# Wide-and-deep recommender: embedding lookups, three-layer network, summed sigmoid output

A Trainium2 kernel in raw Bass, and a series of changes to it. Each change is traced through the code, then its result is given.

The gpsimd queue gathers embedding rows into `emb`, while a few table-0 chunks are fetched row by row from the sync and scalar queues and table 12 is picked by one-hot matmuls into `pick_bank`. The tensor engine walks 46 parts: `turn_part` transposes two tiles into one of two `turn` banks, and `sum_part` multiplies the copied transpose by `w1` into the `first_layer` banks. The scalar engine copies each `turn` bank to an `emb_t` slot, and the vector engine adds it into `emb_sum`. The tail treats the two late tables, 23 and 24, chunk by chunk, applies the second and third layers, and forms each chunk's output in a `total` bank that `squash` reads. All order between engines comes from counting semaphores such as `turned`, `copied`, `added`, `used` and the `late_` family.

## The inputs

The reference program's inputs, by name, type and shape:

~~~text
r_numerical: float32 [512, 13]
r_cat_features: int32 [26, 512]
L0_rec_tables: float32 [26, 6250, 128]
L0_rec_w_wide: float32 [13, 1]
L0_rec_b_wide: float32 [1]
L0_rec_W1: float32 [3341, 256]
L0_rec_b1: float32 [256]
L0_rec_W2: float32 [256, 128]
L0_rec_b2: float32 [128]
L0_rec_W3: float32 [128, 1]
L0_rec_b3: float32 [1]
~~~

## The kernel

This version passes the check below.

~~~python
from contextlib import ExitStack
import concourse.bass as bass
from concourse import mybir
F32 = mybir.dt.float32
I32 = mybir.dt.int32
U8 = mybir.dt.uint8
ALU = mybir.AluOpType
ACT = mybir.ActivationFunctionType
P = 128
LATE_TABLES = (23, 24)
LATE = len(LATE_TABLES)
SLOTS = 6
BY_SYNC = [(0, 2), (0, 3)]
BY_SCALAR = [(0, 1)]
REGS = 32
ROWS_A_STEP = 4
PICK_TABLE = 12
PICK_RING = 6
PICK_PIECE = 4
W1_CUTS = [0, 2, 8, 17, 26]
def build(nc, num, cat, tables, w_wide, b_wide, W1, b1, W2, b2, W3, b3, out):
    B, NUM = num.shape
    T, V, D = tables.shape
    H1, H2 = W2.shape
    CH = B // P
    KH = H1 // P
    K0 = NUM + 1
    BODY = T - LATE
    TILES = LATE * CH
    ROW = D * 4
    PER = V // P
    REST = V - PER * P
    BLOCKS = PER + 1
    HALF = CH // 2
    HW = HALF * P
    PIECES = PER // PICK_PIECE + 1
    assert 0 < REST <= P and PER % PICK_PIECE == 0
    assert LATE == 2 and B == CH * P and D == P and H2 == P and KH == 2 and T * CH <= P and W1_CUTS[-1] == T
    assert all(t == 0 for t, c in BY_SYNC + BY_SCALAR)
    OTHERS = [t for t in range(1, T) if t not in LATE_TABLES and t != PICK_TABLE]
    PARTS = [(t, q) for t in OTHERS[:-4] for q in range(2)] + [(0, 0)]
    PARTS += [(t, q) for t in OTHERS[-4:-1] for q in range(2)] + [(0, 1)]
    PARTS += [(t, q) for t in OTHERS[-1:] for q in range(2)]
    LAST = len(PARTS)
    assert HALF == 2 and LAST == (BODY - 1) * 2 and PARTS[0][1] == 0 and PARTS[1][1] == 1
    PICK_PARTS = (2, LAST - 8)
    PICK_END = LAST - 7
    def tiles(i):
        t, q = PARTS[i]
        return [(t, q + 2 * j) for j in range(HALF)]
    def blocks(i):
        lo, hi = PICK_PARTS
        return range((i - lo) * BLOCKS // (hi - lo), (i + 1 - lo) * BLOCKS // (hi - lo)) if lo <= i < hi else range(0)
    def rows_apart(t, c):
        return (t, c) in BY_SYNC + BY_SCALAR
    BODY_TILES = [(0, 0)] + [tile for i in range(LAST) for tile in tiles(i) if tile != (0, 0) and not rows_apart(*tile)]
    assert BODY_TILES[1] == (1, 0)
    def part_of(t, c):
        return PARTS.index((t, c % 2))
    def by_pool(i):
        return sum(not rows_apart(t, c) for t, c in tiles(i))
    rows = tables.rearrange("t v d -> (t v) d")
    row_bytes = tables.bitcast(U8).rearrange("t v d -> t (v d)")
    ctx = ExitStack()
    with ctx:
        def sb(name, shape, dt=F32):
            return ctx.enter_context(nc.sbuf_tensor(name, shape, dt))
        def bank(name):
            return ctx.enter_context(nc.psum_tensor(name, [P, 512], F32))
        def sem(name):
            return ctx.enter_context(nc.semaphore(name))
        def chunk(c):
            return slice(c * P, (c + 1) * P)
        def late_turn(n):
            return turn[(LAST + n) % 2][:, 0:P]
        def first_half(k, q):
            return first_layer[k][q][:, 0:HW]
        def first_chunk(k, c):
            return first_layer[k][c % 2][:, chunk(c // 2)]
        def second_chunk(c):
            return first_layer[0][c % 2][:, HW + c // 2 * P:HW + (c // 2 + 1) * P]
        def total_of(c):
            return total[c % 2][:, 0:D]
        def by_halves(ap):
            return ap.rearrange("x (j q p) -> x q j p", j=HALF, q=2)
        def sum_chunk(c):
            return emb_sum[:, c % 2, chunk(c // 2)]
        first_cat = sb("first_cat", [P, 1], I32)
        next_cat = sb("next_cat", [P, 1], I32)
        next_lim = sb("next_lim", [P, 1])
        next_neg = sb("next_neg", [P, 1])
        next_sum = sb("next_sum", [P, 1])
        next_row = sb("next_row", [P, 1], I32)
        first_lim = sb("first_lim", [P, 1])
        first_neg = sb("first_neg", [P, 1])
        first_row = sb("first_row", [P, 1], I32)
        cat_sb = sb("cat_sb", [T * CH, P], I32)
        cat_lim = sb("cat_lim", [T * CH, P])
        cat_neg = sb("cat_neg", [T * CH, P])
        cat_row = sb("cat_row", [T * CH, P])
        cat_byte = sb("cat_byte", [T * CH, P], I32)
        base = sb("base", [P, T, CH], I32)
        row_idx = sb("row_idx", [P, T * CH], I32)
        ident = sb("ident", [P, P])
        w1 = sb("w1", [P, T, H1])
        w1_num = sb("w1_num", [NUM, H1])
        vec_rows = sb("vec_rows", [KH + 2, P])
        vec_cols = sb("vec_cols", [P, KH + 2])
        b1_col, b2_col, w3_col = vec_cols[:, 0:KH], vec_cols[:, KH:KH + 1], vec_cols[:, KH + 1:KH + 2]
        ones = sb("ones", [P, D])
        w3_wide = sb("w3_wide", [P, D])
        w_wide_sb = sb("w_wide_sb", [K0, 1])
        w2 = sb("w2", [P, KH, H2])
        b3_sb = sb("b3_sb", [P, 1])
        table_warm = sb("table_warm", [1, 1])
        num_sb = sb("num_sb", [P, CH, K0])
        num_t = sb("num_t", [K0, B])
        wide = sb("wide", [P, CH])
        emb = sb("emb", [P, T, CH, D])
        emb_t = sb("emb_t", [P, SLOTS, HW])
        emb_sum = sb("emb_sum", [P, 2, HW])
        late_t = sb("late_t", [P, TILES, P])
        h1 = sb("h1", [P, KH, B])
        h2 = sb("h2", [H2, B])
        y = sb("y", [P, CH, D])
        block_rows = sb("block_rows", [P, BLOCKS, D])
        pick_cat = sb("pick_cat", [P, B], I32)
        pick_lim = sb("pick_lim", [P, B])
        pick_neg = sb("pick_neg", [P, B])
        row_int = sb("row_int", [P, BLOCKS], I32)
        row_no = sb("row_no", [P, BLOCKS])
        hot = sb("hot", [P, PICK_RING, B])
        pick_t = sb("pick_t", [P, B])
        first_layer = [[bank(f"first_layer{k}_{q}") for q in range(2)] for k in range(KH)]
        turn = [bank(f"turn{i}") for i in range(2)]
        total = [bank(f"total{i}") for i in range(2)]
        idx_bank, num_bank = total
        pick_bank, pick_row = total
        wide_cols, vec_place = total[0][:, 0:CH], total[0][:, CH:CH + KH + 2]
        first_loaded = sem("first_loaded")
        next_loaded = sem("next_loaded")
        cat_loaded = sem("cat_loaded")
        num_loaded = sem("num_loaded")
        w1_num_loaded = sem("w1_num_loaded")
        small_loaded = sem("small_loaded")
        w1_loaded = [sem(f"w1_loaded{i}") for i in range(len(W1_CUTS) - 1)]
        ident_steps = sem("ident_steps")
        base_ready = sem("base_ready")
        ones_ready = sem("ones_ready")
        vecs_ready = sem("vecs_ready")
        w3_ready = sem("w3_ready")
        first_steps = sem("first_steps")
        next_steps = sem("next_steps")
        cat_steps = sem("cat_steps")
        index_turned = sem("index_turned")
        rows_ready = sem("rows_ready")
        bytes_ready = sem("bytes_ready")
        fetched = {tile: sem(f"fetched{tile[0]}_{tile[1]}") for tile in BY_SYNC + BY_SCALAR}
        pick_cat_loaded = sem("pick_cat_loaded")
        blocks_loaded = [sem(f"blocks_loaded{i}") for i in range(PIECES)]
        row_int_ready = sem("row_int_ready")
        row_no_ready = sem("row_no_ready")
        pick_steps = sem("pick_steps")
        hot_ready = sem("hot_ready")
        hot_used = sem("hot_used")
        pick_copied = sem("pick_copied")
        pick_added = sem("pick_added")
        num_turned = sem("num_turned")
        num_copied = sem("num_copied")
        wide_done = sem("wide_done")
        vecs_turned = sem("vecs_turned")
        wide_ready = sem("wide_ready")
        gathered = [sem(f"gathered{t}_{q}") for t, q in PARTS]
        turned = sem("turned")
        copied = sem("copied")
        added = sem("added")
        used = sem("used")
        late_gathered = [sem(f"late_gathered{n}") for n in range(TILES)]
        late_turned = sem("late_turned")
        late_copied = sem("late_copied")
        late_added = sem("late_added")
        h1_low_done = sem("h1_low_done")
        h1_high_done = sem("h1_high_done")
        h1_low_ready = sem("h1_low_ready")
        h1_high_ready = sem("h1_high_ready")
        h2_done = sem("h2_done")
        h2_ready = sem("h2_ready")
        final_done = sem("final_done")
        y_ready = sem("y_ready")
        stored = sem("stored")
        SMALL = 7
        def load_piece(eng, i):
            lo, hi = i * PICK_PIECE, (i + 1) * PICK_PIECE
            if hi <= PER:
                eng.dma_start(block_rows[:, lo:hi, :],
                              tables[PICK_TABLE, 0:PER * P, :].rearrange("(p j) d -> p j d", j=PER)[:, lo:hi, :]
                              ).then_inc(blocks_loaded[i], 16)
            else:
                eng.dma_start(block_rows[0:REST, PER, :], tables[PICK_TABLE, PER * P:V, :]).then_inc(blocks_loaded[i], 16)
        def load_places(eng, t, c, lo):
            regs = [eng.alloc_register(f"at{c}_{lo + i}") for i in range(REGS)]
            eng.load(regs, cat_byte[t * CH + c:t * CH + c + 1, lo:lo + REGS])
            return regs
        def fetch_row(eng, reg, t, c, b):
            at = eng.snap(reg, donate=True, min_val=0, max_val=(V - 1) * ROW)
            eng.dma_start(emb[b:b + 1, t, c, :].bitcast(U8), row_bytes[t:t + 1, bass.ds(at, ROW)]
                          ).then_inc(fetched[t, c], 16)
        block = ctx.enter_context(nc.Block())
        @block.sync
        def _(sp):
            with nc.allow_non_contiguous_dma(reason="one index for each partition"):
                sp.dma_start(first_cat[:, :], cat[0:1, 0:P].rearrange("a p -> p a")).then_inc(first_loaded, 16)
                sp.dma_start(next_cat[:, :], cat[1:2, 0:P].rearrange("a p -> p a")).then_inc(next_loaded, 16)
            for i, loaded in enumerate(w1_loaded):
                lo, hi = W1_CUTS[i], W1_CUTS[i + 1]
                sp.dma_start(w1[:, lo:hi, :], W1[NUM + lo * D:NUM + hi * D, :].rearrange("(t d) n -> d t n", d=D)
                             ).then_inc(loaded, 16)
            sp.wait_ge(bytes_ready, 1)
            for t, c in BY_SYNC:
                for lo in range(0, P, REGS):
                    regs = load_places(sp, t, c, lo)
                    for i in range(REGS):
                        fetch_row(sp, regs[i], t, c, lo + i)
                    del regs
            sp.wait_ge(late_gathered[TILES - 1], 16)
            for c in range(CH):
                sp.wait_ge(y_ready, c + 1)
                sp.dma_start(out[chunk(c), :], y[:, c, :]).then_inc(stored, 16)
            sp.wait_ge(stored, 16 * CH)
        @block.gpsimd
        def _(gp):
            nc.gpsimd.memset(ident[:, :], 0.0).then_inc(ident_steps, 1)
            gp.wait_ge(ident_steps, 1)
            nc.gpsimd.affine_select(out=ident[:, :], in_=ident[:, :], compare_op=ALU.not_equal, fill=1.0,
                                    base=0, pattern=[[-1, P]], channel_multiplier=1).then_inc(ident_steps, 1)
            nc.gpsimd.iota(base[:, :, :], pattern=[[V, T], [0, CH]], base=0,
                           channel_multiplier=0).then_inc(base_ready, 1)
            nc.gpsimd.iota(row_int[:, 0:PER], pattern=[[1, PER]], base=0, channel_multiplier=PER
                           ).then_inc(row_int_ready, 1)
            nc.gpsimd.iota(row_int[:, PER:BLOCKS], pattern=[[1, 1]], base=PER * P, channel_multiplier=1
                           ).then_inc(row_int_ready, 1)
            def gather(t, c, index, landed):
                nc.gpsimd.indirect_dma_start(emb[:, t, c, :], None, rows, bass.IndirectOffsetOnAxis(ap=index, axis=0)
                                             ).then_inc(landed, 16)
            def column(t, c):
                return row_idx[:, t * CH + c:t * CH + c + 1]
            gp.wait_ge(first_steps, 3)
            gather(0, 0, first_row[:, :], gathered[part_of(0, 0)])
            gp.wait_ge(next_steps, 4)
            gather(1, 0, next_row[:, :], gathered[part_of(1, 0)])
            gp.wait_ge(rows_ready, 1)
            for t, c in BODY_TILES[2:]:
                gather(t, c, column(t, c), gathered[part_of(t, c)])
            for n in range(TILES):
                c, g = divmod(n, LATE)
                gather(LATE_TABLES[g], c, column(LATE_TABLES[g], c), late_gathered[n])
        @block.tensor
        def _(pe):
            pe.wait_ge(ident_steps, 2)
            pe.wait_ge(cat_steps, 3)
            nc.tensor.transpose(idx_bank[:, 0:T * CH], cat_row[:, :],
                                ident[0:T * CH, 0:T * CH]).then_inc(index_turned, 1)
            pe.wait_ge(num_loaded, 16)
            pe.wait_ge(ones_ready, 1)
            for c in range(CH):
                mm = nc.tensor.transpose(num_bank[0:K0, chunk(c)], num_sb[:, c, :], ident[:, :])
            mm.then_inc(num_turned, 1)
            pe.wait_ge(num_copied, 1)
            pe.wait_ge(w1_num_loaded, 16)
            for q in range(2):
                cols = by_halves(num_t[0:NUM, :])[:, q, :, :]
                for k in range(KH):
                    nc.tensor.matmul(first_half(k, q), w1_num[:, chunk(k)], cols, start=True, stop=True)
            def turn_part(i):
                if by_pool(i):
                    pe.wait_ge(gathered[i], 16 * by_pool(i))
                if i >= 2:
                    pe.wait_ge(added, i - 1)
                for j, (t, c) in enumerate(tiles(i)):
                    if (t, c) in fetched:
                        pe.wait_ge(fetched[t, c], 16 * P)
                    mm = nc.tensor.transpose(turn[i % 2][:, chunk(j)], emb[:, t, c, :], ident[:, :])
                mm.then_inc(turned, 1)
            def wait_w1(t, seen=set()):
                part = max(i for i, lo in enumerate(W1_CUTS) if lo <= t)
                if part not in seen:
                    pe.wait_ge(w1_loaded[part], 16)
                    seen.add(part)
            def sum_part(i):
                t, q = PARTS[i]
                wait_w1(t)
                pe.wait_ge(copied, i + 1)
                for k in range(KH):
                    mm = nc.tensor.matmul(first_half(k, q), w1[:, t, chunk(k)], emb_t[:, i % SLOTS, :],
                                          start=False, stop=False, skip_group_check=True)
                mm.then_inc(used, 1)
            def pick_block(j):
                if j == 0:
                    pe.wait_ge(vecs_ready, 1)
                if j % PICK_PIECE == 0:
                    pe.wait_ge(blocks_loaded[j // PICK_PIECE], 16)
                pe.wait_ge(hot_ready, j + 1)
                n = P if j < PER else REST
                mm = nc.tensor.matmul(pick_bank[:, :], block_rows[0:n, j, :], hot[0:n, j % PICK_RING, :],
                                      start=(j == 0), stop=(j == PER))
                mm.then_inc(hot_used, 1)
            def sum_picked():
                pe.wait_ge(pick_copied, 1)
                wait_w1(PICK_TABLE)
                for q in range(2):
                    for k in range(KH):
                        nc.tensor.matmul(first_half(k, q), w1[:, PICK_TABLE, chunk(k)], by_halves(pick_t[:, :])[:, q, :, :],
                                         start=False, stop=False, skip_group_check=True)
            def small_products():
                pe.wait_ge(small_loaded, 16 * SMALL)
                for c in range(CH):
                    mm = nc.tensor.matmul(wide_cols[:, c:c + 1], num_t[:, chunk(c)], w_wide_sb[:, :],
                                          start=True, stop=True)
                mm.then_inc(wide_done, 1)
                nc.tensor.transpose(vec_place, vec_rows[:, :],
                                    ident[0:KH + 2, 0:KH + 2]).then_inc(vecs_turned, 1)
            turn_part(0)
            for i in range(LAST):
                if i + 1 < LAST:
                    turn_part(i + 1)
                for j in blocks(i):
                    pick_block(j)
                if i + 1 < LAST:
                    sum_part(i)
                if i == PICK_PARTS[0] - 1:
                    small_products()
                if i == PICK_END:
                    sum_picked()
            def turn_tile(n):
                c, g = divmod(n, LATE)
                pe.wait_ge(late_gathered[n], 16)
                if n < 2:
                    pe.wait_ge(added, LAST - 1 + n)
                else:
                    pe.wait_ge(late_added, n - 1)
                nc.tensor.transpose(late_turn(n), emb[:, LATE_TABLES[g], c, :], ident[:, :]
                                    ).then_inc(late_turned, 1)
            def sum_tile(n):
                c, g = divmod(n, LATE)
                pe.wait_ge(late_copied, n + 1)
                if c >= 2:
                    pe.wait_ge(h2_ready, c - 1)
                for k, done in enumerate([h1_low_done, h1_high_done]):
                    mm = nc.tensor.matmul(first_chunk(k, c), w1[:, LATE_TABLES[g], chunk(k)], late_t[:, n, :],
                                          start=False, stop=False, skip_group_check=True)
                    if g == LATE - 1:
                        mm.then_inc(done, 1)
            def begin_total(c):
                pe.wait_ge(late_added, (c + 1) * LATE)
                if c >= 2:
                    pe.wait_ge(y_ready, c - 1)
                nc.tensor.matmul(total_of(c), sum_chunk(c), ident[:, :], start=True, stop=False, skip_group_check=True)
            def layer2(c):
                for k, ready in enumerate([h1_low_ready, h1_high_ready]):
                    pe.wait_ge(ready, c + 1)
                    mm = nc.tensor.matmul(second_chunk(c), w2[:, k, :], h1[:, k, chunk(c)],
                                          start=False, stop=False, skip_group_check=True)
                mm.then_inc(h2_done, 1)
            def layer3(c):
                pe.wait_ge(h2_ready, c + 1)
                if c == 0:
                    pe.wait_ge(w3_ready, 1)
                nc.tensor.matmul(total_of(c), h2[:, chunk(c)], w3_wide[:, :],
                                 start=False, stop=True, skip_group_check=True).then_inc(final_done, 1)
            for c in range(CH):
                n = c * LATE
                turn_tile(n)
                if c == 0:
                    sum_part(LAST - 1)
                else:
                    sum_tile(n - 1)
                if c >= 2:
                    layer3(c - 2)
                sum_tile(n)
                turn_tile(n + 1)
                if c >= 1:
                    layer2(c - 1)
                if 1 <= c < CH - 1:
                    begin_total(c - 1)
            sum_tile(TILES - 1)
            begin_total(CH - 2)
            layer3(CH - 2)
            layer2(CH - 1)
            begin_total(CH - 1)
            layer3(CH - 1)
        @block.vector
        def _(dve):
            nc.vector.memset(num_sb[:, :, NUM:K0], 1.0).then_inc(ones_ready, 1)
            nc.vector.memset(ones[:, :], 1.0).then_inc(ones_ready, 1)
            dve.wait_ge(first_loaded, 16)
            nc.vector.tensor_scalar(first_lim[:, :], first_cat[:, :], float(-V), float(V - 1), ALU.max, ALU.min
                                    ).then_inc(first_steps, 1)
            nc.vector.tensor_scalar(first_neg[:, :], first_cat[:, :], 0.0, float(V), ALU.is_lt, ALU.mult
                                    ).then_inc(first_steps, 1)
            dve.wait_ge(first_steps, 2)
            nc.vector.tensor_tensor(first_row[:, :], first_neg[:, :], first_lim[:, :], ALU.add
                                    ).then_inc(first_steps, 1)
            dve.wait_ge(cat_loaded, 16)
            nc.vector.tensor_scalar(cat_lim[:, :], cat_sb[:, :], float(-V), float(V - 1), ALU.max, ALU.min
                                    ).then_inc(cat_steps, 1)
            nc.vector.tensor_scalar(cat_neg[:, :], cat_sb[:, :], 0.0, float(V), ALU.is_lt, ALU.mult
                                    ).then_inc(cat_steps, 1)
            dve.wait_ge(next_loaded, 16)
            nc.vector.tensor_scalar(next_lim[:, :], next_cat[:, :], float(-V), float(V - 1), ALU.max, ALU.min
                                    ).then_inc(next_steps, 1)
            nc.vector.tensor_scalar(next_neg[:, :], next_cat[:, :], 0.0, float(V), ALU.is_lt, ALU.mult
                                    ).then_inc(next_steps, 1)
            dve.wait_ge(cat_steps, 2)
            nc.vector.tensor_tensor(cat_row[:, :], cat_neg[:, :], cat_lim[:, :], ALU.add).then_inc(cat_steps, 1)
            dve.wait_ge(next_steps, 2)
            nc.vector.tensor_tensor(next_sum[:, :], next_neg[:, :], next_lim[:, :], ALU.add).then_inc(next_steps, 1)
            dve.wait_ge(next_steps, 3)
            nc.vector.tensor_scalar(next_row[:, :], next_sum[:, :], float(V), None, ALU.add).then_inc(next_steps, 1)
            dve.wait_ge(base_ready, 1)
            dve.wait_ge(index_turned, 1)
            nc.vector.tensor_tensor(row_idx[:, :], idx_bank[:, 0:T * CH], base[:, :, :].rearrange("p t c -> p (t c)"),
                                    ALU.add).then_inc(rows_ready, 1)
            nc.vector.tensor_scalar(cat_byte[:, :], cat_row[:, :], float(ROW), None, ALU.mult).then_inc(bytes_ready, 1)
            dve.wait_ge(num_turned, 1)
            nc.vector.tensor_copy(num_t[:, :], num_bank[0:K0, :]).then_inc(num_copied, 1)
            dve.wait_ge(row_int_ready, 2)
            nc.vector.tensor_copy(row_no[:, :], row_int[:, :]).then_inc(row_no_ready, 1)
            dve.wait_ge(pick_cat_loaded, 16)
            nc.vector.tensor_scalar(pick_lim[:, :], pick_cat[:, :], float(-V), float(V - 1), ALU.max, ALU.min
                                    ).then_inc(pick_steps, 1)
            dve.wait_ge(pick_steps, 1)
            nc.vector.tensor_scalar(pick_neg[:, :], pick_lim[:, :], 0.0, float(V), ALU.is_lt, ALU.mult
                                    ).then_inc(pick_steps, 1)
            dve.wait_ge(pick_steps, 2)
            nc.vector.tensor_tensor(pick_row[:, :], pick_neg[:, :], pick_lim[:, :], ALU.add).then_inc(pick_steps, 1)
            dve.wait_ge(pick_steps, 3)
            dve.wait_ge(row_no_ready, 1)
            def hot_block(j):
                if j >= PICK_RING:
                    dve.wait_ge(hot_used, j - PICK_RING + 1)
                nc.vector.tensor_scalar(hot[:, j % PICK_RING, :], pick_row[:, :], row_no[:, j:j + 1], None, ALU.is_equal
                                        ).then_inc(hot_ready, 1)
            def small_steps():
                dve.wait_ge(wide_done, 1)
                dve.wait_ge(vecs_turned, 1)
                dve.wait_ge(small_loaded, 16 * SMALL)
                nc.vector.tensor_scalar(wide[:, :], wide_cols, 0.0, b3_sb[:, 0:1], ALU.max, ALU.add
                                        ).then_inc(wide_ready, 1)
                nc.vector.tensor_copy(vec_cols[:, :], vec_place).then_inc(vecs_ready, 1)
                dve.wait_ge(vecs_ready, 1)
                dve.wait_ge(ones_ready, 2)
                nc.vector.tensor_scalar(w3_wide[:, :], ones[:, :], w3_col, None, ALU.mult).then_inc(w3_ready, 1)
            for j in blocks(PICK_PARTS[0]):
                hot_block(j)
            for i, (_, q) in enumerate(PARTS):
                dve.wait_ge(copied, i + 1)
                if i < 2:
                    nc.vector.tensor_copy(emb_sum[:, q, :], turn[i][:, 0:HW]).then_inc(added, 1)
                else:
                    dve.wait_ge(added, i)
                    if i > PICK_END:
                        dve.wait_ge(pick_added, 2)
                    nc.vector.tensor_tensor(emb_sum[:, q, :], turn[i % 2][:, 0:HW], emb_sum[:, q, :], ALU.add
                                            ).then_inc(added, 1)
                if i == PICK_PARTS[0] - 1:
                    small_steps()
                if i >= PICK_PARTS[0]:
                    for j in blocks(i + 1):
                        hot_block(j)
                if i == PICK_END:
                    dve.wait_ge(pick_copied, 1)
                    dve.wait_ge(added, i + 1)
                    for q in range(2):
                        sums = emb_sum[:, q, :].rearrange("d (j p) -> d j p", j=HALF)
                        nc.vector.tensor_tensor(sums, by_halves(pick_bank[:, :])[:, q, :, :], sums, ALU.add
                                                ).then_inc(pick_added, 1)
            def relu_h1_high(c):
                dve.wait_ge(h1_high_done, c + 1)
                nc.vector.tensor_scalar(h1[:, 1, chunk(c)], first_chunk(1, c), b1_col[:, 1:2], 0.0,
                                        ALU.add, ALU.max).then_inc(h1_high_ready, 1)
            def relu_h2(c):
                dve.wait_ge(h2_done, c + 1)
                nc.vector.tensor_scalar(h2[:, chunk(c)], second_chunk(c), b2_col, 0.0, ALU.add, ALU.max
                                        ).then_inc(h2_ready, 1)
            def add_tile(n):
                c, g = divmod(n, LATE)
                dve.wait_ge(late_copied, n + 1)
                if n == 0:
                    dve.wait_ge(added, LAST)
                else:
                    dve.wait_ge(late_added, n)
                nc.vector.tensor_tensor(sum_chunk(c), late_turn(n), sum_chunk(c), ALU.add).then_inc(late_added, 1)
            for c in range(CH):
                add_tile(c * LATE)
                if c >= 1:
                    relu_h1_high(c - 1)
                add_tile(c * LATE + 1)
                if c >= 1:
                    relu_h2(c - 1)
            relu_h1_high(CH - 1)
            relu_h2(CH - 1)
        @block.scalar
        def _(act):
            act.dma_start(cat_sb[:, :], cat.rearrange("t (c p) -> (t c) p", p=P)).then_inc(cat_loaded, 16)
            act.wait_ge(ones_ready, 1)
            act.dma_start(num_sb[:, :, 0:NUM], num.rearrange("(c p) k -> p c k", p=P)).then_inc(num_loaded, 16)
            act.dma_start(w1_num[:, :], W1[0:NUM, :]).then_inc(w1_num_loaded, 16)
            act.dma_start(w_wide_sb[0:NUM, :], w_wide).then_inc(small_loaded, 16)
            act.dma_start(w_wide_sb[NUM:K0, :], b_wide.unsqueeze(0)).then_inc(small_loaded, 16)
            act.dma_start(b3_sb[:, :], b3.partition_broadcast(P)).then_inc(small_loaded, 16)
            act.dma_start(vec_rows[0:KH, :], b1.rearrange("(k p) -> k p", p=P)).then_inc(small_loaded, 16)
            act.dma_start(vec_rows[KH:KH + 1, :], b2.unsqueeze(0)).then_inc(small_loaded, 16)
            act.dma_start(vec_rows[KH + 1:KH + 2, :], W3.rearrange("p a -> a p")).then_inc(small_loaded, 16)
            act.dma_start(w2[:, :, :], W2.rearrange("(k p) n -> p k n", p=P)).then_inc(small_loaded, 16)
            act.dma_start(pick_cat[:, :], cat[PICK_TABLE, :].partition_broadcast(P)).then_inc(pick_cat_loaded, 16)
            act.wait_ge(ident_steps, 2)
            nc.scalar.activation(table_warm[:, :], ident[0:1, 0:1], ACT.Sigmoid)
            act.wait_ge(bytes_ready, 1)
            places = [(t, c, b) for t, c in BY_SCALAR for b in range(P)]
            regs = []
            for i in range(LAST):
                act.wait_ge(turned, i + 1)
                if i >= SLOTS:
                    act.wait_ge(used, i - SLOTS + 1)
                nc.scalar.copy(emb_t[:, i % SLOTS, :], turn[i % 2][:, 0:HW]).then_inc(copied, 1)
                if i == PICK_PARTS[1] - 1:
                    act.wait_ge(hot_used, BLOCKS)
                    nc.scalar.copy(pick_t[:, :], pick_bank[:, :]).then_inc(pick_copied, 1)
                if i < PIECES:
                    load_piece(act, i)
                for t, c, b in places[i * ROWS_A_STEP:(i + 1) * ROWS_A_STEP]:
                    if b % REGS == 0:
                        regs = load_places(act, t, c, b)
                    fetch_row(act, regs.pop(0), t, c, b)
            def copy_tile(n):
                act.wait_ge(late_turned, n + 1)
                nc.scalar.copy(late_t[:, n, :], late_turn(n)).then_inc(late_copied, 1)
            def relu_h1_low(c):
                act.wait_ge(h1_low_done, c + 1)
                nc.scalar.activation(h1[:, 0, chunk(c)], first_chunk(0, c), ACT.Relu,
                                     bias=b1_col[:, 0:1]).then_inc(h1_low_ready, 1)
            def squash(c):
                act.wait_ge(final_done, c + 1)
                nc.scalar.activation(y[:, c, :], total_of(c), ACT.Sigmoid,
                                     bias=wide[:, c:c + 1]).then_inc(y_ready, 1)
            act.wait_ge(vecs_ready, 1)
            act.wait_ge(wide_ready, 1)
            for c in range(CH):
                copy_tile(c * LATE)
                if c >= 1:
                    relu_h1_low(c - 1)
                if c >= 3:
                    squash(c - 3)
                copy_tile(c * LATE + 1)
            relu_h1_low(CH - 1)
            for c in range(CH - 3, CH):
                squash(c)
_NAMES = ["r_numerical", "r_cat_features", "L0_rec_tables", "L0_rec_w_wide", "L0_rec_b_wide", "L0_rec_W1",
          "L0_rec_b1", "L0_rec_W2", "L0_rec_b2", "L0_rec_W3", "L0_rec_b3"]
def kernel(**inputs):
    import numpy as np
    import concourse.bacc as bacc
    from concourse import mybir
    from concourse.bass_utils import run_bass_kernel_spmd
    nc = bacc.Bacc("TRN2", target_bir_lowering=False, num_devices=1)
    arrays, args = {}, []
    for name in _NAMES:
        a = np.ascontiguousarray(inputs[name])
        arrays[f"in_{name}"] = a
        args.append(nc.dram_tensor(f"in_{name}", a.shape, mybir.dt.from_np(a.dtype), kind="ExternalInput").ap())
    shape = (inputs["r_numerical"].shape[0], inputs["L0_rec_tables"].shape[2])
    args.append(nc.dram_tensor("out", shape, mybir.dt.float32, kind="ExternalOutput").ap())
    build(nc, *args)
    result = run_bass_kernel_spmd(nc, [arrays], core_ids=[0])
    return result.results[0]["out"]
~~~

## The check

Each version is built for the chip and then run in the instruction-level simulator with its race detector on. The run must end, and the outputs must be finite and agree with the reference within bounds. A version can fail by a data race (a PSUM bank conflict among them), a semaphore race, a deadlock, NaN or inf, wrong values, a read of memory that it has not written, or a refusal by the build. The simulator fills memory that was never written with NaN and refuses most reads of bytes that still belong to an earlier tile.

## Change 1, to the kernel above

~~~diff
--- before.py
+++ after.py
@@ -205,7 +205,7 @@
             at = eng.snap(reg, donate=True, min_val=0, max_val=(V - 1) * ROW)
             eng.dma_start(emb[b:b + 1, t, c, :].bitcast(U8), row_bytes[t:t + 1, bass.ds(at, ROW)]
                           ).then_inc(fetched[t, c], 16)
-        block = ctx.enter_context(nc.Block())
+        block = ctx.enter_context(nc.Block(no_gpsimd_drain=True))
         @block.sync
         def _(sp):
             with nc.allow_non_contiguous_dma(reason="one index for each partition"):
@@ -222,7 +222,6 @@
                     for i in range(REGS):
                         fetch_row(sp, regs[i], t, c, lo + i)
                     del regs
-            sp.wait_ge(late_gathered[TILES - 1], 16)
             for c in range(CH):
                 sp.wait_ge(y_ready, c + 1)
                 sp.dma_start(out[chunk(c), :], y[:, c, :]).then_inc(stored, 16)
@@ -405,13 +404,13 @@
                                     ).then_inc(cat_steps, 1)
             nc.vector.tensor_scalar(cat_neg[:, :], cat_sb[:, :], 0.0, float(V), ALU.is_lt, ALU.mult
                                     ).then_inc(cat_steps, 1)
+            dve.wait_ge(cat_steps, 2)
+            nc.vector.tensor_tensor(cat_row[:, :], cat_neg[:, :], cat_lim[:, :], ALU.add).then_inc(cat_steps, 1)
             dve.wait_ge(next_loaded, 16)
             nc.vector.tensor_scalar(next_lim[:, :], next_cat[:, :], float(-V), float(V - 1), ALU.max, ALU.min
                                     ).then_inc(next_steps, 1)
             nc.vector.tensor_scalar(next_neg[:, :], next_cat[:, :], 0.0, float(V), ALU.is_lt, ALU.mult
                                     ).then_inc(next_steps, 1)
-            dve.wait_ge(cat_steps, 2)
-            nc.vector.tensor_tensor(cat_row[:, :], cat_neg[:, :], cat_lim[:, :], ALU.add).then_inc(cat_steps, 1)
             dve.wait_ge(next_steps, 2)
             nc.vector.tensor_tensor(next_sum[:, :], next_neg[:, :], next_lim[:, :], ALU.add).then_inc(next_steps, 1)
             dve.wait_ge(next_steps, 3)
@@ -453,7 +452,10 @@
             for j in blocks(PICK_PARTS[0]):
                 hot_block(j)
             for i, (_, q) in enumerate(PARTS):
-                dve.wait_ge(copied, i + 1)
+                dve.wait_ge(turned, i + 1)
+                if i >= SLOTS:
+                    dve.wait_ge(used, i - SLOTS + 1)
+                nc.vector.tensor_copy(emb_t[:, i % SLOTS, :], turn[i % 2][:, 0:HW]).then_inc(copied, 1)
                 if i < 2:
                     nc.vector.tensor_copy(emb_sum[:, q, :], turn[i][:, 0:HW]).then_inc(added, 1)
                 else:
@@ -467,8 +469,10 @@
                 if i >= PICK_PARTS[0]:
                     for j in blocks(i + 1):
                         hot_block(j)
+                if i == PICK_PARTS[1] - 1:
+                    dve.wait_ge(hot_used, BLOCKS)
+                    nc.vector.tensor_copy(pick_t[:, :], pick_bank[:, :]).then_inc(pick_copied, 1)
                 if i == PICK_END:
-                    dve.wait_ge(pick_copied, 1)
                     dve.wait_ge(added, i + 1)
                     for q in range(2):
                         sums = emb_sum[:, q, :].rearrange("d (j p) -> d j p", j=HALF)
@@ -495,9 +499,10 @@
                 if c >= 1:
                     relu_h1_high(c - 1)
                 add_tile(c * LATE + 1)
-                if c >= 1:
+                if 1 <= c < CH - 1:
                     relu_h2(c - 1)
             relu_h1_high(CH - 1)
+            relu_h2(CH - 2)
             relu_h2(CH - 1)
         @block.scalar
         def _(act):
@@ -520,12 +525,6 @@
             regs = []
             for i in range(LAST):
                 act.wait_ge(turned, i + 1)
-                if i >= SLOTS:
-                    act.wait_ge(used, i - SLOTS + 1)
-                nc.scalar.copy(emb_t[:, i % SLOTS, :], turn[i % 2][:, 0:HW]).then_inc(copied, 1)
-                if i == PICK_PARTS[1] - 1:
-                    act.wait_ge(hot_used, BLOCKS)
-                    nc.scalar.copy(pick_t[:, :], pick_bank[:, :]).then_inc(pick_copied, 1)
                 if i < PIECES:
                     load_piece(act, i)
                 for t, c, b in places[i * ROWS_A_STEP:(i + 1) * ROWS_A_STEP]:
@@ -549,12 +548,12 @@
                 copy_tile(c * LATE)
                 if c >= 1:
                     relu_h1_low(c - 1)
-                if c >= 3:
-                    squash(c - 3)
+                if c >= 2:
+                    squash(c - 2)
                 copy_tile(c * LATE + 1)
             relu_h1_low(CH - 1)
-            for c in range(CH - 3, CH):
-                squash(c)
+            squash(CH - 2)
+            squash(CH - 1)
 _NAMES = ["r_numerical", "r_cat_features", "L0_rec_tables", "L0_rec_w_wide", "L0_rec_b_wide", "L0_rec_W1",
           "L0_rec_b1", "L0_rec_W2", "L0_rec_b2", "L0_rec_W3", "L0_rec_b3"]
 def kernel(**inputs):
~~~

The change moves the `emb_t` and `pick_t` copies from the scalar to the vector engine, reorders late `relu_h2` and `squash` calls and the `cat_row` step, and drops the drain and a `late_gathered` wait. Two things are to be checked: whether each `turn` bank is fully read before `turn_part` rewrites it, and whether the vector engine's waits on `used` and `hot_used` can always be met.

Part `i` uses `turn[i % 2]`, so `turn_part(i)` reuses the bank of part `i - 2`. Both readers are now vector instructions: the `emb_t` copy raises `copied`, and the `emb_sum` step raises `added`. The tensor queue holds `sum_part(i - 2)` ahead of `turn_part(i)`, and it waits for `copied` at `i - 1`; `turn_part(i)` itself waits for `added` at `i - 1`. Both counts include part `i - 2`, so both reads are over.

At part `i` the vector engine waits for `used` at `i - 5`, raised by `sum_part(i - 6)`. On the vector queue that work needs only the setup and the copies, adds, `hot` blocks and `small_steps` of earlier parts.

A `hot_block` queued after part `i` waits for a pick block of tensor iteration `i + 1` or earlier. Ahead of it stand `turn_part(i + 2)`, needing `added` at `i + 1`, and `sum_part(i)`, needing `copied` at `i + 1`; part `i` has issued both. The wait for `BLOCKS` follows part 37, and the last pick blocks stand behind `turn_part(38)`, which needs `added` at only 37. Every wait has its source ahead of it.

Verdict: it passes the check.

Result: the version passed the check.

## Change 2, on top of change 1

~~~diff
--- before.py
+++ after.py
@@ -80,7 +80,7 @@
         def second_chunk(c):
             return first_layer[0][c % 2][:, HW + c // 2 * P:HW + (c // 2 + 1) * P]
         def total_of(c):
-            return total[c % 2][:, 0:D]
+            return total[c % 2][:, c // 2 * D:(c // 2 + 1) * D]
         def by_halves(ap):
             return ap.rearrange("x (j q p) -> x q j p", j=HALF, q=2)
         def sum_chunk(c):
@@ -176,6 +176,7 @@
         added = sem("added")
         used = sem("used")
         late_gathered = [sem(f"late_gathered{n}") for n in range(TILES)]
+        totals_begun = sem("totals_begun")
         late_turned = sem("late_turned")
         late_copied = sem("late_copied")
         late_added = sem("late_added")
@@ -336,7 +337,7 @@
                 if n < 2:
                     pe.wait_ge(added, LAST - 1 + n)
                 else:
-                    pe.wait_ge(late_added, n - 1)
+                    pe.wait_ge(late_copied, n - 1)
                 nc.tensor.transpose(late_turn(n), emb[:, LATE_TABLES[g], c, :], ident[:, :]
                                     ).then_inc(late_turned, 1)
             def sum_tile(n):
@@ -350,10 +351,9 @@
                     if g == LATE - 1:
                         mm.then_inc(done, 1)
             def begin_total(c):
-                pe.wait_ge(late_added, (c + 1) * LATE)
-                if c >= 2:
-                    pe.wait_ge(y_ready, c - 1)
-                nc.tensor.matmul(total_of(c), sum_chunk(c), ident[:, :], start=True, stop=False, skip_group_check=True)
+                pe.wait_ge(added, LAST)
+                nc.tensor.matmul(total_of(c), sum_chunk(c), ident[:, :], start=(c < 2), stop=False, skip_group_check=True
+                                 ).then_inc(totals_begun, 1)
             def layer2(c):
                 for k, ready in enumerate([h1_low_ready, h1_high_ready]):
                     pe.wait_ge(ready, c + 1)
@@ -362,6 +362,7 @@
                 mm.then_inc(h2_done, 1)
             def layer3(c):
                 pe.wait_ge(h2_ready, c + 1)
+                pe.wait_ge(late_added, (c + 1) * LATE)
                 if c == 0:
                     pe.wait_ge(w3_ready, 1)
                 nc.tensor.matmul(total_of(c), h2[:, chunk(c)], w3_wide[:, :],
@@ -373,19 +374,26 @@
                     sum_part(LAST - 1)
                 else:
                     sum_tile(n - 1)
-                if c >= 2:
+                if c == 1:
+                    begin_total(2)
+                    begin_total(3)
+                if 2 <= c < CH - 1:
                     layer3(c - 2)
-                sum_tile(n)
+                if c == CH - 1:
+                    sum_tile(n)
                 turn_tile(n + 1)
-                if c >= 1:
+                if c == 0:
+                    begin_total(0)
+                    begin_total(1)
+                if c < CH - 1:
+                    sum_tile(n)
+                if 1 <= c < CH - 1:
                     layer2(c - 1)
-                if 1 <= c < CH - 1:
-                    begin_total(c - 1)
+            layer3(CH - 3)
             sum_tile(TILES - 1)
-            begin_total(CH - 2)
+            layer2(CH - 2)
+            layer2(CH - 1)
             layer3(CH - 2)
-            layer2(CH - 1)
-            begin_total(CH - 1)
             layer3(CH - 1)
         @block.vector
         def _(dve):
@@ -404,13 +412,13 @@
                                     ).then_inc(cat_steps, 1)
             nc.vector.tensor_scalar(cat_neg[:, :], cat_sb[:, :], 0.0, float(V), ALU.is_lt, ALU.mult
                                     ).then_inc(cat_steps, 1)
-            dve.wait_ge(cat_steps, 2)
-            nc.vector.tensor_tensor(cat_row[:, :], cat_neg[:, :], cat_lim[:, :], ALU.add).then_inc(cat_steps, 1)
             dve.wait_ge(next_loaded, 16)
             nc.vector.tensor_scalar(next_lim[:, :], next_cat[:, :], float(-V), float(V - 1), ALU.max, ALU.min
                                     ).then_inc(next_steps, 1)
             nc.vector.tensor_scalar(next_neg[:, :], next_cat[:, :], 0.0, float(V), ALU.is_lt, ALU.mult
                                     ).then_inc(next_steps, 1)
+            dve.wait_ge(cat_steps, 2)
+            nc.vector.tensor_tensor(cat_row[:, :], cat_neg[:, :], cat_lim[:, :], ALU.add).then_inc(cat_steps, 1)
             dve.wait_ge(next_steps, 2)
             nc.vector.tensor_tensor(next_sum[:, :], next_neg[:, :], next_lim[:, :], ALU.add).then_inc(next_steps, 1)
             dve.wait_ge(next_steps, 3)
@@ -488,12 +496,12 @@
                                         ).then_inc(h2_ready, 1)
             def add_tile(n):
                 c, g = divmod(n, LATE)
-                dve.wait_ge(late_copied, n + 1)
-                if n == 0:
-                    dve.wait_ge(added, LAST)
-                else:
+                dve.wait_ge(totals_begun, c + 1)
+                dve.wait_ge(late_gathered[n], 16)
+                if n > 0:
                     dve.wait_ge(late_added, n)
-                nc.vector.tensor_tensor(sum_chunk(c), late_turn(n), sum_chunk(c), ALU.add).then_inc(late_added, 1)
+                nc.vector.tensor_tensor(total_of(c), total_of(c), emb[:, LATE_TABLES[g], c, :], ALU.add
+                                        ).then_inc(late_added, 1)
             for c in range(CH):
                 add_tile(c * LATE)
                 if c >= 1:
~~~

The change gives each chunk its own `total` columns, begins totals from `emb_sum` early, adds late embeddings there with `add_tile`, and reorders the tail. Two things are to be checked: whether tensor, vector and scalar accesses to one `total` bank never overlap in time, and whether `begin_total(2)` and `begin_total(3)`, with `start=False`, overwrite their columns rather than add to old contents.

`total_of(0)` and `total_of(2)` are columns 0 to 127 and 128 to 255 of one bank, `total[0]`. `add_tile(0)` waits for `totals_begun` at 1 and for `late_gathered[0]`, then reads and writes that bank. `begin_total(2)` stands in the tensor pass `c == 1` and waits only for `added` at 46. Between `begin_total(0)` and it, the tensor queue waits on late gathers and on `late_copied`, which the scalar engine raises; no wait names `late_added`. A vector write and a tensor write therefore meet in `total[0]` unordered. Separate columns do not help: the Trainium skill ("PSUM — Partial Sum Buffer") forbids two engines in one bank and quadrant together.

`begin_total(0)` has `start=True`, which clears the written bits of the whole bank. Vector writes do not set them, so `begin_total(2)` overwrites its columns. That place holds.

A second fault lies later: `add_tile(4)` has no wait on `y_ready`, so it can meet `layer3(0)` or `squash(0)` in `total[0]`. `layer3(0)` stands in pass `c == 2`, behind `begin_total(2)`, so the first collision is met first.

Verdict: it fails with a data race.

Result: the version failed with a data race.

~~~text
PsumBankConflict: PSUM bank conflict (core 0): PE WRITE(total0) and the earlier DVE WRITE(total0) both use PSUM bank 6, partitions 0-31, and nothing orders them: the earlier instruction is DVE instruction #167 and engine PE is only synchronized with DVE instructions through #166. Two engines may not access one 2048-byte PSUM bank within the same 32-partition quadrant at the same time, reads included and whether or not their bytes overlap (here partitions 0-127 on DVE and 0-127 on PE): the bank is one single-ported RAM per partition and the hardware does not arbitrate. On trn2 the NEFF runs to completion and NRT reports TRAINIUM_NC_ERROR_TYPE_PSUM_COLLISION (NRT_EXEC_COMPLETED_WITH_ERR, code 1004), a colliding read can return corrupted data and a colliding Activation or DVE write is mostly dropped; measured for every pairing of a PE write, an Activation read or write and a DVE read or write in one block, clean across quadrants and across banks. Order the two with a semaphore wait, or put them on different banks. (neuron-cc's scheduler fences such pairs, in a pass concourse does not run; Tile serializes the accesses to each PSUM bank.)
[cut]
~~~

## Change 3, on top of change 1

~~~diff
--- before.py
+++ after.py
@@ -80,7 +80,7 @@
         def second_chunk(c):
             return first_layer[0][c % 2][:, HW + c // 2 * P:HW + (c // 2 + 1) * P]
         def total_of(c):
-            return total[c % 2][:, 0:D]
+            return total[c % 2][:, c // 2 * D:(c // 2 + 1) * D]
         def by_halves(ap):
             return ap.rearrange("x (j q p) -> x q j p", j=HALF, q=2)
         def sum_chunk(c):
@@ -176,6 +176,7 @@
         added = sem("added")
         used = sem("used")
         late_gathered = [sem(f"late_gathered{n}") for n in range(TILES)]
+        totals_begun = sem("totals_begun")
         late_turned = sem("late_turned")
         late_copied = sem("late_copied")
         late_added = sem("late_added")
@@ -336,7 +337,7 @@
                 if n < 2:
                     pe.wait_ge(added, LAST - 1 + n)
                 else:
-                    pe.wait_ge(late_added, n - 1)
+                    pe.wait_ge(late_copied, n - 1)
                 nc.tensor.transpose(late_turn(n), emb[:, LATE_TABLES[g], c, :], ident[:, :]
                                     ).then_inc(late_turned, 1)
             def sum_tile(n):
@@ -349,11 +350,12 @@
                                           start=False, stop=False, skip_group_check=True)
                     if g == LATE - 1:
                         mm.then_inc(done, 1)
-            def begin_total(c):
-                pe.wait_ge(late_added, (c + 1) * LATE)
-                if c >= 2:
-                    pe.wait_ge(y_ready, c - 1)
-                nc.tensor.matmul(total_of(c), sum_chunk(c), ident[:, :], start=True, stop=False, skip_group_check=True)
+            def begin_totals():
+                pe.wait_ge(added, LAST)
+                for c in range(CH):
+                    mm = nc.tensor.matmul(total_of(c), sum_chunk(c), ident[:, :], start=(c < 2), stop=False,
+                                          skip_group_check=True)
+                mm.then_inc(totals_begun, 1)
             def layer2(c):
                 for k, ready in enumerate([h1_low_ready, h1_high_ready]):
                     pe.wait_ge(ready, c + 1)
@@ -362,6 +364,7 @@
                 mm.then_inc(h2_done, 1)
             def layer3(c):
                 pe.wait_ge(h2_ready, c + 1)
+                pe.wait_ge(late_added, (c + 1) * LATE)
                 if c == 0:
                     pe.wait_ge(w3_ready, 1)
                 nc.tensor.matmul(total_of(c), h2[:, chunk(c)], w3_wide[:, :],
@@ -371,21 +374,18 @@
                 turn_tile(n)
                 if c == 0:
                     sum_part(LAST - 1)
+                    begin_totals()
                 else:
+                    if c >= 2:
+                        layer3(c - 2)
                     sum_tile(n - 1)
-                if c >= 2:
-                    layer3(c - 2)
                 sum_tile(n)
                 turn_tile(n + 1)
                 if c >= 1:
                     layer2(c - 1)
-                if 1 <= c < CH - 1:
-                    begin_total(c - 1)
             sum_tile(TILES - 1)
-            begin_total(CH - 2)
+            layer2(CH - 1)
             layer3(CH - 2)
-            layer2(CH - 1)
-            begin_total(CH - 1)
             layer3(CH - 1)
         @block.vector
         def _(dve):
@@ -404,13 +404,13 @@
                                     ).then_inc(cat_steps, 1)
             nc.vector.tensor_scalar(cat_neg[:, :], cat_sb[:, :], 0.0, float(V), ALU.is_lt, ALU.mult
                                     ).then_inc(cat_steps, 1)
-            dve.wait_ge(cat_steps, 2)
-            nc.vector.tensor_tensor(cat_row[:, :], cat_neg[:, :], cat_lim[:, :], ALU.add).then_inc(cat_steps, 1)
             dve.wait_ge(next_loaded, 16)
             nc.vector.tensor_scalar(next_lim[:, :], next_cat[:, :], float(-V), float(V - 1), ALU.max, ALU.min
                                     ).then_inc(next_steps, 1)
             nc.vector.tensor_scalar(next_neg[:, :], next_cat[:, :], 0.0, float(V), ALU.is_lt, ALU.mult
                                     ).then_inc(next_steps, 1)
+            dve.wait_ge(cat_steps, 2)
+            nc.vector.tensor_tensor(cat_row[:, :], cat_neg[:, :], cat_lim[:, :], ALU.add).then_inc(cat_steps, 1)
             dve.wait_ge(next_steps, 2)
             nc.vector.tensor_tensor(next_sum[:, :], next_neg[:, :], next_lim[:, :], ALU.add).then_inc(next_steps, 1)
             dve.wait_ge(next_steps, 3)
@@ -488,21 +488,22 @@
                                         ).then_inc(h2_ready, 1)
             def add_tile(n):
                 c, g = divmod(n, LATE)
-                dve.wait_ge(late_copied, n + 1)
-                if n == 0:
-                    dve.wait_ge(added, LAST)
-                else:
+                dve.wait_ge(totals_begun, 1)
+                if c >= 2:
+                    dve.wait_ge(y_ready, c - 1)
+                if n > 0:
                     dve.wait_ge(late_added, n)
-                nc.vector.tensor_tensor(sum_chunk(c), late_turn(n), sum_chunk(c), ALU.add).then_inc(late_added, 1)
+                dve.wait_ge(late_gathered[n], 16)
+                nc.vector.tensor_tensor(total_of(c), total_of(c), emb[:, LATE_TABLES[g], c, :], ALU.add
+                                        ).then_inc(late_added, 1)
             for c in range(CH):
-                add_tile(c * LATE)
                 if c >= 1:
                     relu_h1_high(c - 1)
+                add_tile(c * LATE)
                 add_tile(c * LATE + 1)
-                if 1 <= c < CH - 1:
+                if c >= 1:
                     relu_h2(c - 1)
             relu_h1_high(CH - 1)
-            relu_h2(CH - 2)
             relu_h2(CH - 1)
         @block.scalar
         def _(act):
~~~

The change begins all four totals at once in separate `total` columns, has `add_tile` add gathered embeddings into them, and reorders the tail. Two things are to be checked: whether the waits on `totals_begun`, `y_ready` and `late_added` keep engines from using one `total` bank together, and whether the `y_ready` wait in `add_tile` can be met given the order of `layer3` and `squash`.

`begin_totals` issues four products and attaches `totals_begun` to the last. The Trainium skill ("TensorE: Matmul & The Clock Gate") says matmuls complete in program order, so a count of 1 covers all four before `add_tile(0)` starts. In `total[0]` the order is then: two adds, `late_added` at 2, `layer3(0)`, `final_done` at 1, `squash(0)`, `y_ready` at 1, `add_tile(4)` and `add_tile(5)`, `late_added` at 6, `layer3(2)`, `final_done` at 3, `squash(2)`. `total[1]` follows the same chain with counts 4, 2, 2, 8 and 4. Each step waits for the one before, so no two engines use a bank at once.

`add_tile(4)` needs `squash(0)`, hence `layer3(0)`. On the tensor queue that product stands behind `turn_tile(4)`, which waits for `late_copied` at 3 and no later add. `layer3(0)` needs `relu_h2(0)`, which is ahead of `add_tile(4)` on the vector queue. `relu_h1_low(1)` ahead of `squash(0)` needs `sum_tile(3)`, fed by `copy_tile(3)`. For `add_tile(6)`, `layer3(1)` needs `relu_h2(1)` and `late_added` at 4, both earlier. The waits are met.

Verdict: it passes the check.

Result: the version passed the check.

## Change 4, to the kernel above

~~~diff
--- before.py
+++ after.py
@@ -222,7 +222,6 @@
                     for i in range(REGS):
                         fetch_row(sp, regs[i], t, c, lo + i)
                     del regs
-            sp.wait_ge(late_gathered[TILES - 1], 16)
             for c in range(CH):
                 sp.wait_ge(y_ready, c + 1)
                 sp.dma_start(out[chunk(c), :], y[:, c, :]).then_inc(stored, 16)
~~~

The change removes the sync engine's wait on `late_gathered[TILES - 1]` before it stores the output chunks. Two things are to be checked: whether `y_ready` alone orders each store after the complete write of its `y` chunk, and whether every gather that signals `late_gathered` is still awaited by some engine before the kernel ends.

The store of chunk `c` follows `sp.wait_ge(y_ready, c + 1)`. Only `squash` raises `y_ready`, once per call, with the increment on the activation that writes all of `y[:, c, :]`. The scalar queue holds the calls in the order 0, 1, 2, 3, and that engine's queue is strictly in order, so a count of `c + 1` means chunk `c` is complete. Nothing writes `y` afterwards. The removed wait concerned `emb`, which the store never reads.

The eight late gathers raise `late_gathered[0]` to `late_gathered[7]` by 16 each. `turn_tile(n)` still has `pe.wait_ge(late_gathered[n], 16)`, for every `n` from 0 to 7. `layer3(3)` stands behind `turn_tile(7)` on the tensor queue, `squash(3)` waits for its `final_done` at 4, and the last store waits for `y_ready` at 4. The sync engine then waits for `stored` at 64. All late gathers have therefore landed before the last store is even issued, and the body gathers are awaited in `turn_part`.

Verdict: it passes the check.

Result: the version passed the check.

## Change 5, on top of change 3

~~~diff
--- before.py
+++ after.py
@@ -80,7 +80,7 @@
         def second_chunk(c):
             return first_layer[0][c % 2][:, HW + c // 2 * P:HW + (c // 2 + 1) * P]
         def total_of(c):
-            return total[c % 2][:, c // 2 * D:(c // 2 + 1) * D]
+            return total[c % 2][:, 0:D]
         def by_halves(ap):
             return ap.rearrange("x (j q p) -> x q j p", j=HALF, q=2)
         def sum_chunk(c):
@@ -127,6 +127,7 @@
         pick_cat = sb("pick_cat", [P, B], I32)
         pick_lim = sb("pick_lim", [P, B])
         pick_neg = sb("pick_neg", [P, B])
+        pick_row = sb("pick_row", [P, B])
         row_int = sb("row_int", [P, BLOCKS], I32)
         row_no = sb("row_no", [P, BLOCKS])
         hot = sb("hot", [P, PICK_RING, B])
~~~

The change returns `total_of` to columns `0:D` for every chunk and adds an SBUF tensor named `pick_row`. Two things are to be checked: whether the name `pick_row` refers to storage that stays intact while `hot_block` reads it, and whether chunks sharing a `total` bank keep separate sums when `begin_totals` issues all four products together.

`pick_row = sb("pick_row", [P, B])` is followed by `pick_bank, pick_row = total`, so by the time the engines' code is built the name means `total[1]`; the new SBUF tensor is never used. Between the write of `pick_row` and the last `hot_block`, nothing else writes `total[1]`: `wide_cols`, `vec_place` and `pick_bank` are all in `total[0]`, and `begin_totals` waits for `added` at 46. That place holds.

`total_of(0)` and `total_of(2)` are now the same columns 0 to 127 of `total[0]`, and `total_of(1)` and `total_of(3)` the same columns of `total[1]`. In `begin_totals` the product for `c` = 0 has `start=True` and sets the written bits of these columns. The product for `c` = 2 has `start=False`, finds them set, and adds. `total[0]` begins as the sums of chunks 0 and 2 together, and `total[1]` as those of 1 and 3.

`squash(0)` thus includes chunk 2's part of `emb_sum`, and `squash(2)` reads a bank that also kept chunk 0's late tiles and third layer. The `y_ready` waits still order the engines, so the kernel ends, with all four chunks wrong.

Verdict: it gives wrong values.

Result: the version gave wrong values.

~~~text
output 0 (512, 128): relative error 5.265e-02 (under 2e-2 is asked for); farthest at (421, 93): 0.3219352066516876 for 0.41683879494667053
~~~
